# Layer norm, spectral filter with code correction, and 64-expert routed feed-forward

A Trainium2 kernel in raw Bass, and a series of changes to it. Each change is traced through the code, then its result is given.

The kernel normalises 4096 tokens, builds a filter matrix `circ` from a box-counting dimension, corrects code bits, and routes each token over 64 experts; the active experts are compacted into `order` and handled in pairs. The pair loop runs twice, once per half of 2048 tokens, with `HB` equal to 4 blocks of 512; pair 0 is the shared expert from `sw_h` and `sw_l`, and pairs 1 to `n_pairs` are routed. SP loads one pair at a time into the single buffer `raw` and coefficients into `cb[0]` or `cb[1]`; ACT rounds `raw` into `w_h[b]` and DVE writes the remainder into `w_l[b]`, each alternating between two buffers. For each block PE computes gate and up, ACT applies Silu, DVE multiplies, Pool scales by the coefficient, ACT and DVE split the product, and PE accumulates the down product in `y_ps`. Counting semaphores, one set per half in `H`, order all of it.

## The inputs

The reference program's inputs, by name, type and shape:

~~~text
L0_attn_x: float32 [16, 256, 128]
L0_attn_W_el: float32 [128, 24]
L0_attn_b_el: float32 [24]
L0_attn_W_le: float32 [24, 128]
L0_attn_b_le: float32 [128]
L0_ffn_router_w: float32 [64, 128]
L0_ffn_e_bias: float32 [64]
L0_ffn_Wg: float32 [64, 128, 64]
L0_ffn_Wu: float32 [64, 128, 64]
L0_ffn_Wd: float32 [64, 64, 128]
L0_ffn_SWg: float32 [128, 128]
L0_ffn_SWu: float32 [128, 128]
L0_ffn_SWd: float32 [128, 128]
~~~

## The kernel

This version passes the check below.

~~~python
from contextlib import ExitStack
import concourse.bass as bass
from concourse import mybir
ALU = mybir.AluOpType
ACT = mybir.ActivationFunctionType
AX = mybir.AxisListType
F32 = mybir.dt.float32
F32R = mybir.dt.float32r
BF16 = mybir.dt.bfloat16
I32 = mybir.dt.int32
P = 128
D = 128
CODE = 24
CHECK = 12
NE = 64
NG = 8
GE = NE // NG
TOPG = 4
DI = 64
PAIR = 2
NPAIR = NE // PAIR
SCALE = 2.5
LN_EPS = 1e-5
FD_EPS = 1e-10
SCALES = (2, 4, 8, 16, 32)
BIG = 3.0e38
SIG_HALF = 2.0 ** -24
C_IDENT = 0
C_DFT = 128
C_HB = 256
C_WB = 384
C_TRI = 512
C_IOTA = 576
C_KA = 640
C_KA2 = 641
C_EIDX = 642
C_ONE = 643
C_LX = 644
NCONST = 652
def recurrent_block_kernel(nc, x, const, w_el, wle_pad, bel_col, router_t, e_bias, wgu, wd, shared, out):
    T = x.shape[0]
    NT = T // P
    NCH = 4
    CT = NT // NCH
    QT = NT // 4
    BLK = 512
    TB = BLK // P
    NB = T // BLK
    HALF = T // 2
    HB = HALF // BLK
    ND = 2 * HB
    x_rows = x.rearrange("(p j) e -> p (j e)", j=NT)
    out_rows = out.rearrange("(p j) e -> p (j e)", j=NT)
    coef_dram = nc.dram_tensor("coef_by_expert", [NE, T], F32).ap()
    with ExitStack() as ctx:
        def sb(name, shape, dt=F32):
            return ctx.enter_context(nc.sbuf_tensor(name, shape, dt))
        def sem(name):
            return ctx.enter_context(nc.semaphore(name))
        gu_ps = ctx.enter_context(nc.psum_tensor("gu_ps", [P, 4, BLK], F32))
        y_ps = ctx.enter_context(nc.psum_tensor("y_ps", [P, 4, BLK], F32))
        x_sb = sb("x_sb", [P, NT * D])
        cst = sb("cst", [P, NCONST])
        wel_sb = sb("wel_sb", [P, CODE])
        wle_sb = sb("wle_sb", [P, 4 * D])
        bel_sb = sb("bel_sb", [P, 1])
        rt_sb = sb("rt_sb", [P, NE])
        eb_sb = sb("eb_sb", [P, NE])
        bn6 = sb("bn6", [P, NT, 6])
        mv = sb("mv", [P, NT, 2])
        std = sb("std", [P, NT])
        rstd = sb("rstd", [P, NT])
        xn = sb("xn", [P, NT * D])
        xh = sb("xh", [P, T], F32R)
        xl = sb("xl", [P, T], F32R)
        mm = sb("mm", [P, 2, NCH])
        mm2 = sb("mm2", [P, 2])
        mmr = sb("mmr", [P, 2])
        den = sb("den", [1, 2])
        blk = sb("blk", [1, 1024])
        over = sb("over", [1, 1024])
        sums = sb("sums", [1, 8])
        cnt = sb("cnt", [1, 8])
        dim = sb("dim", [1, 4])
        dimc = sb("dimc", [P, 1])
        ang = sb("ang", [P, 12])
        dft_f = sb("dft_f", [P, D])
        circ = sb("circ", [P, D])
        circ_h = sb("circ_h", [P, D], F32R)
        circ_l = sb("circ_l", [P, D], F32R)
        cel_h = sb("cel_h", [P, 4, D], F32R)
        cel_l = sb("cel_l", [P, 4, D], F32R)
        hb_bf = sb("hb_bf", [P, P], BF16)
        wb_bf = sb("wb_bf", [P, P], BF16)
        bits = sb("bits", [P, 2 * BLK], BF16)
        syn = sb("syn", [P, 2 * BLK], BF16)
        pat = sb("pat", [P, 2 * BLK], BF16)
        corr = sb("corr", [P, 2 * BLK], F32R)
        wle_h = sb("wle_h", [P, 4 * D], F32R)
        wle_l = sb("wle_l", [P, 4 * D], F32R)
        s_sb = sb("s_sb", [P, NT * D])
        rt_h = sb("rt_h", [P, NE], F32R)
        rt_l = sb("rt_l", [P, NE], F32R)
        score = sb("score", [P, NT, NE])
        sfc = sb("sfc", [P, CT, NE])
        hi4 = sb("hi4", [P, CT * NG, 4])
        lo4 = sb("lo4", [P, CT * NG, 4])
        hi2 = sb("hi2", [P, CT * NG, 2])
        lo2 = sb("lo2", [P, CT * NG, 2])
        lo2b = sb("lo2b", [P, CT * NG, 2])
        top1 = sb("top1", [P, CT * NG])
        sec1 = sb("sec1", [P, CT * NG])
        sec2 = sb("sec2", [P, CT * NG])
        gsx = sb("gsx", [P, CT, TOPG + NG])
        gtop = sb("gtop", [P, CT, 8])
        gtaken = sb("gtaken", [P, CT, TOPG + NG])
        gmask = sb("gmask", [P, CT * NG])
        masked = sb("masked", [P, CT, NE])
        etop = sb("etop", [P, CT, 8])
        taken = sb("taken", [P, CT, NE])
        anyc = sb("anyc", [P, NCH, NE])
        used = sb("used", [P, NCH, NE])
        wsel = sb("wsel", [P, CT, NE])
        wsum = sb("wsum", [P, CT])
        winv = sb("winv", [P, CT])
        coef = sb("coef", [P, 2, CT, NE])
        coef_t = sb("coef_t", [P, NCH, BLK])
        act_c = sb("act_c", [NE, 1])
        rk = sb("rk", [NE, 6])
        place = sb("place", [NE, NE])
        order = sb("order", [1, NE + 2 * PAIR], I32)
        nact = sb("nact", [1, 1], I32)
        WP = 3 * D
        raw = sb("raw", [P, WP])
        sraw = sb("sraw", [P, WP])
        sw_h = sb("sw_h", [P, WP], F32R)
        sw_l = sb("sw_l", [P, WP], F32R)
        w_h = [sb(f"w_h{b}", [P, WP], F32R) for b in range(2)]
        w_l = [sb(f"w_l{b}", [P, WP], F32R) for b in range(2)]
        cb = [sb(f"cb{b}", [P, HALF]) for b in range(2)]
        ones = sb("ones", [P, BLK])
        sg = [sb(f"sg{b}", [P, BLK]) for b in range(2)]
        mt = [sb(f"mt{b}", [P, BLK]) for b in range(2)]
        ht = [sb(f"ht{b}", [P, BLK]) for b in range(2)]
        hh = [sb(f"hh{b}", [P, BLK], F32R) for b in range(2)]
        hl = [sb(f"hl{b}", [P, BLK], F32R) for b in range(2)]
        res = xn[:, 0:HALF]
        gt = xn[:, HALF:T].rearrange("p (b n) -> p b n", n=BLK)
        ident = cst[:, C_IDENT:C_IDENT + P]
        dft = cst[:, C_DFT:C_DFT + D]
        x_in = [sem(f"x_in{c}") for c in range(NCH)]
        cst_in = sem("cst_in")
        small_in = sem("small_in")
        dve_step = sem("dve_step")
        act_step = sem("act_step")
        pool_step = sem("pool_step")
        var_ready = sem("var_ready")
        std_ready = sem("std_ready")
        xn_ready = sem("xn_ready")
        xt_ready = sem("xt_ready")
        xh_ready = sem("xh_ready")
        xl_ready = sem("xl_ready")
        rt_h_ready = sem("rt_h_ready")
        rt_l_ready = sem("rt_l_ready")
        logit_ready = sem("logit_ready")
        score_ready = sem("score_ready")
        mm_ready = sem("mm_ready")
        mmr_ready = sem("mmr_ready")
        cnt_ready = sem("cnt_ready")
        ln_ready = sem("ln_ready")
        dim_ready = sem("dim_ready")
        dimb_ready = sem("dimb_ready")
        ang_ready = sem("ang_ready")
        sin_ready = sem("sin_ready")
        dftf_ready = sem("dftf_ready")
        circ_ps_ready = sem("circ_ps_ready")
        circ_ready = sem("circ_ready")
        circ_h_ready = sem("circ_h_ready")
        circ_l_ready = sem("circ_l_ready")
        cel_ps_ready = sem("cel_ps_ready")
        cel_h_ready = sem("cel_h_ready")
        cel_l_ready = sem("cel_l_ready")
        zero_ready = sem("zero_ready")
        hbwb_ready = sem("hbwb_ready")
        wle_h_ready = sem("wle_h_ready")
        wle_l_ready = sem("wle_l_ready")
        lat_ready = sem("lat_ready")
        bits_ready = sem("bits_ready")
        syn_ps_ready = sem("syn_ps_ready")
        syn_ready = sem("syn_ready")
        wt_ps_ready = sem("wt_ps_ready")
        corr_ready = sem("corr_ready")
        s_ps_ready = sem("s_ps_ready")
        s_ready = sem("s_ready")
        coef_ready = sem("coef_ready")
        coeft_ps_ready = sem("coeft_ps_ready")
        coeft_ready = sem("coeft_ready")
        coeft_out = [sem(f"coeft_out{c}") for c in range(NCH)]
        used_ready = sem("used_ready")
        used_ps_ready = sem("used_ps_ready")
        active_ready = sem("active_ready")
        rank_ps_ready = sem("rank_ps_ready")
        place_ready = sem("place_ready")
        order_ps_ready = sem("order_ps_ready")
        order_ready = sem("order_ready")
        sw_h_ready = sem("sw_h_ready")
        sw_l_ready = sem("sw_l_ready")
        H = []
        for h in range(2):
            H.append({n: sem(f"{n}_{h}") for n in (
                "raw_in", "cb_in0", "cb_in1", "w_h_ready", "w_l_ready", "g_ready", "u_ready", "silu_ready",
                "m_ready", "h_ready", "hh_ready", "hl_ready", "down_done", "gt_ready", "gback_ready",
                "gs_ready", "res_ready", "res_out")})
        block = ctx.enter_context(nc.Block())
        def tile(buf, j):
            return buf[:, j * D:(j + 1) * D]
        def blocks_of(h, b):
            return slice(h * HALF + b * BLK, h * HALF + (b + 1) * BLK)
        def pairs(n_active):
            return (n_active + 1) // 2
        @block.sync
        def _(sp):
            sp.dma_start(cst[:, :], const).then_inc(cst_in, 16)
            w = CT * D
            for c in range(NCH):
                sp.dma_start(x_sb[:, c * w:(c + 1) * w], x_rows[:, c * w:(c + 1) * w]).then_inc(x_in[c], 16)
            for dst, src in ((rt_sb, router_t), (wel_sb, w_el), (wle_sb, wle_pad), (bel_sb, bel_col), (sraw, shared)):
                sp.dma_start(dst[:, :], src).then_inc(small_in, 16)
            sp.dma_start(eb_sb[:, :], e_bias.to_broadcast([P, NE])).then_inc(small_in, 16)
            by_tile = coef_dram.rearrange("e (c t a p) -> e c t a p", c=NCH, a=2, p=P)
            for c in range(NCH):
                sp.wait_ge(coeft_ready, c + 1)
                for a in range(2):
                    sp.dma_start(by_tile[:, c, :, a, :],
                                 coef_t[a * NE:(a + 1) * NE, c, :].rearrange("e (t p) -> e t p", p=P)
                                 ).then_inc(coeft_out[c], 16)
            for c in range(NCH):
                sp.wait_ge(coeft_out[c], 32)
            sp.wait_ge(order_ready, 3)
            n_pairs = pairs(sp.value_load(nact[0:1, 0:1], min_val=1, max_val=NE))
            def experts(k):
                return [sp.value_load(order[0:1, bass.ds(PAIR * (k - 1) + m, 1)], min_val=0, max_val=NE - 1)
                        for m in range(PAIR)]
            gate_up = raw[:, 0:2 * D].rearrange("p (what m i) -> p m what i", what=2, m=PAIR)
            def load_weights(h, chosen):
                s = H[h]
                for m, e in enumerate(chosen):
                    pick = bass.ds(e, 1)
                    sp.dma_start(gate_up[:, m], wgu[pick].rearrange("a h w i -> (a h) w i")).then_inc(s["raw_in"], 16)
                    sp.dma_start(raw[m * DI:(m + 1) * DI, 2 * D:3 * D],
                                 wd[pick].rearrange("a i h -> (a i) h")).then_inc(s["raw_in"], 16)
            def load_coefs(h, chosen, b):
                for m, e in enumerate(chosen):
                    sp.dma_start(cb[b][m * DI:(m + 1) * DI, :],
                                 coef_dram[bass.ds(e, 1), h * HALF:(h + 1) * HALF].to_broadcast([DI, HALF])
                                 ).then_inc(H[h][f"cb_in{b}"], 16)
            for h in range(2):
                s = H[h]
                chosen = experts(1)
                if h == 1:
                    o = H[0]
                    sp.wait_ge(o["w_l_ready"], n_pairs + 1)
                load_weights(h, chosen)
                if h == 1:
                    sp.wait_ge(o["h_ready"], (n_pairs + 1) * HB)
                    sp.wait_ge(o["cb_in0"], (n_pairs + 2) // 2 * 32)
                    sp.wait_ge(o["cb_in1"], (n_pairs + 1) // 2 * 32)
                load_coefs(h, chosen, 0)
                def load_next(k, b):
                    chosen = experts(k + 1)
                    sp.wait_ge(s["w_l_ready"], k)
                    load_weights(h, chosen)
                    sp.wait_ge(s["h_ready"], k * HB)
                    load_coefs(h, chosen, b)
                load_next(1, 1)
                with sp.Fori(0, NPAIR // 2) as i:
                    for b in range(2):
                        k = i * 2 + (b + 2)
                        with sp.If(k <= n_pairs):
                            load_next(k, b)
                for g in range(HB):
                    sp.wait_ge(s["res_ready"], g + 1)
                    at = slice((h * HALF // BLK + g) * BLK, (h * HALF // BLK + g + 1) * BLK)
                    sp.dma_start(out_rows[:, at], res[:, g * BLK:(g + 1) * BLK]).then_inc(s["res_out"], 16)
            for h in range(2):
                sp.wait_ge(H[h]["res_out"], 16 * HB)
        @block.tensor
        def _(pe):
            def mm3(out_ap, lhs, rhs, start=True):
                (lh, ll), (rh, rl) = lhs, rhs
                pe.matmul(out_ap, ll, rh, start=start, stop=False, skip_group_check=True)
                pe.matmul(out_ap, lh, rl, start=False, stop=False, skip_group_check=True)
                return pe.matmul(out_ap, lh, rh, start=False, stop=True, skip_group_check=True)
            pe.wait_ge(cst_in, 16)
            def transposes(g):
                pe.wait_ge(xn_ready, g // 2 + 1)
                if g >= 4:
                    pe.wait_ge(xl_ready, g - 3)
                for t in range(TB):
                    last = pe.transpose(gu_ps[:, g % 4, t * P:(t + 1) * P], tile(xn, g * TB + t), ident)
                last.then_inc(xt_ready, 1)
            def logits(g):
                pe.wait_ge(xl_ready, g + 1)
                if g == 0:
                    pe.wait_ge(rt_l_ready, 1)
                for t in range(TB):
                    j = g * TB + t
                    at = j % CT * NE
                    last = mm3(y_ps[:, j // CT, at:at + NE], (tile(xh, j), tile(xl, j)), (rt_h[:, :], rt_l[:, :]))
                last.then_inc(logit_ready, 1)
            for g in range(NB + 1):
                if g < NB:
                    transposes(g)
                if g >= 1:
                    logits(g - 1)
            misc = gu_ps[:, 3, :]
            pe.wait_ge(xl_ready, NB)
            pe.wait_ge(dim_ready, 1)
            pe.matmul(misc[:, 0:1], cst[0:1, C_ONE:C_ONE + 1].to_broadcast([1, P]), dim[0:1, 3:4], start=True, stop=True).then_inc(dimb_ready, 1)
            pe.wait_ge(dftf_ready, 1)
            pe.matmul(misc[:, 128:256], dft_f[:, :], dft, start=True, stop=True).then_inc(circ_ps_ready, 1)
            pe.wait_ge(circ_ready, 1)
            pe.matmul(misc[:, 256:256 + CODE], circ[:, :], wel_sb[:, :], start=True, stop=True).then_inc(cel_ps_ready, 1)
            pe.wait_ge(cel_l_ready, 1)
            for c in range(2):
                for q in range(4):
                    at = slice(q * QT * P + c * BLK, q * QT * P + (c + 1) * BLK)
                    o = gu_ps[:, c, :]
                    pe.matmul(o, cel_l[:, q, :], xh[:, at], start=(q == 0), stop=False)
                    pe.matmul(o, cel_h[:, q, :], xl[:, at], start=False, stop=False)
                    last = pe.matmul(o, cel_h[:, q, :], xh[:, at], start=False, stop=(q == 3))
                last.then_inc(lat_ready, 1)
            pe.wait_ge(hbwb_ready, 2)
            for c in range(2):
                pe.wait_ge(bits_ready, c + 1)
                pe.matmul(gu_ps[:, 2 + c, :], hb_bf[:, :], bits[:, c * BLK:(c + 1) * BLK],
                          start=True, stop=True).then_inc(syn_ps_ready, 1)
            for c in range(2):
                pe.wait_ge(syn_ready, c + 1)
                pe.matmul(gu_ps[:, c, :], wb_bf[:, :], syn[:, c * BLK:(c + 1) * BLK],
                          start=True, stop=True).then_inc(wt_ps_ready, 1)
            pe.wait_ge(circ_l_ready, 1)
            pe.wait_ge(wle_l_ready, 1)
            pe.wait_ge(corr_ready, 2)
            for g in range(NB):
                if g >= 4:
                    pe.wait_ge(s_ready, g - 3)
                for t in range(TB):
                    j = g * TB + t
                    q, c = divmod(j, QT)
                    o = gu_ps[:, g % 4, t * D:(t + 1) * D]
                    mm3(o, (tile(xh, j), tile(xl, j)), (circ_h[:, :], circ_l[:, :]))
                    cc = corr[:, c * P:(c + 1) * P]
                    pe.matmul(o, cc, wle_l[:, q * D:(q + 1) * D], start=False, stop=False, skip_group_check=True)
                    last = pe.matmul(o, cc, wle_h[:, q * D:(q + 1) * D], start=False, stop=True,
                                     skip_group_check=True)
                last.then_inc(s_ps_ready, 1)
            for c in range(NCH):
                pe.wait_ge(coef_ready, c + 1)
                pe.wait_ge(score_ready, c + 1)
                for t in range(CT // 2):
                    last = pe.transpose(y_ps[:, c, t * P:(t + 1) * P],
                                        coef[:, c % 2, 2 * t:2 * t + 2, :].rearrange("p t e -> p (t e)"), ident)
                last.then_inc(coeft_ps_ready, 1)
            pe.wait_ge(s_ready, NB)
            pe.wait_ge(used_ready, 1)
            for c in range(NCH):
                last = pe.matmul(misc[0:NE, 0:1], used[:, c, :], cst[:, C_ONE:C_ONE + 1], start=(c == 0),
                                 stop=(c == NCH - 1))
            last.then_inc(used_ps_ready, 1)
            pe.wait_ge(active_ready, 1)
            pe.matmul(misc[0:NE, 8:9], cst[0:NE, C_TRI:C_TRI + NE], act_c[:, :], start=True, stop=True)
            pe.matmul(misc[0:NE, 9:10], cst[0:NE, C_ONE:C_ONE + 1].to_broadcast([NE, NE]), act_c[:, :],
                      start=True, stop=True).then_inc(rank_ps_ready, 1)
            pe.wait_ge(place_ready, 1)
            pe.matmul(misc[0:1, 64:64 + NE], cst[0:NE, C_EIDX:C_EIDX + 1], place[:, :],
                      start=True, stop=True).then_inc(order_ps_ready, 1)
            pe.wait_ge(order_ready, 3)
            pe.wait_ge(coeft_ready, NCH)
            pe.wait_ge(sw_l_ready, 1)
            n_pairs = pairs(pe.value_load(nact[0:1, 0:1], min_val=1, max_val=NE))
            S = (sw_h, sw_l)
            W = [(w_h[b], w_l[b]) for b in range(2)]
            def down(h, n, b, w, first):
                s = H[h]
                pe.wait_ge(s["hl_ready"], n + 1)
                wh, wl = (v[:, 2 * D:3 * D] for v in w)
                mm3(y_ps[:, b, :], (wh, wl), (hh[b % 2][:, :], hl[b % 2][:, :]),
                    start=first).then_inc(s["down_done"], 1)
            def pair(h, k, w, before):
                s = H[h]
                for b in range(HB):
                    n = k * HB + b
                    if not isinstance(n, int) or n >= 2:
                        pe.wait_ge(s["m_ready"], n - 1)
                    at = blocks_of(h, b)
                    for what, name in ((0, "g_ready"), (1, "u_ready")):
                        wh, wl = (v[:, what * D:(what + 1) * D] for v in w)
                        mm3(gu_ps[:, 2 * (b % 2) + what, :], (wh, wl), (xh[:, at], xl[:, at])).then_inc(s[name], 1)
                    if b >= 2:
                        down(h, n - 2, b - 2, w, before is None)
                    elif before is not None:
                        down(h, n - 2, b + 2, before, before is S)
            for h in range(2):
                s = H[h]
                if h == 1:
                    pe.wait_ge(H[0]["gs_ready"], HB)
                pair(h, 0, S, None)
                pe.wait_ge(s["w_l_ready"], 1)
                pair(h, 1, W[0], S)
                with pe.Fori(0, NPAIR // 2) as i:
                    for b in range(2):
                        k = i * 2 + (b + 2)
                        with pe.If(k <= n_pairs):
                            pe.wait_ge(s["w_l_ready"], k)
                            pair(h, k, W[1 - b], W[b])
                last_n = n_pairs * HB
                with pe.If((n_pairs % 2) > 0):
                    down(h, last_n + 2, 2, W[0], False)
                    down(h, last_n + 3, 3, W[0], False)
                with pe.Else():
                    down(h, last_n + 2, 2, W[1], False)
                    down(h, last_n + 3, 3, W[1], False)
                for g in range(HB):
                    pe.wait_ge(s["gt_ready"], g + 1)
                    for t in range(TB):
                        last = pe.transpose(gu_ps[:, g, t * P:(t + 1) * P], gt[:, g, t * P:(t + 1) * P], ident)
                    last.then_inc(s["gback_ready"], 1)
        @block.scalar
        def _(act):
            def chain(ins, count):
                ins.then_inc(act_step, 1)
                act.wait_ge(act_step, count)
            act.wait_ge(small_in, 96)
            act.activation(rt_h[:, :], rt_sb[:, :], ACT.Copy).then_inc(rt_h_ready, 1)
            act.activation(sw_h[:, :], sraw[:, :], ACT.Copy).then_inc(sw_h_ready, 1)
            act.activation(wle_h[:, :], wle_sb[:, :], ACT.Copy).then_inc(wle_h_ready, 1)
            for c in range(NCH):
                act.wait_ge(var_ready, c + 1)
                act.activation(std[:, c * CT:(c + 1) * CT], mv[:, c * CT:(c + 1) * CT, 1], ACT.Sqrt,
                               ).then_inc(std_ready, 1)
            for g in range(NB):
                act.wait_ge(xt_ready, g + 1)
                act.activation(xh[:, g * BLK:(g + 1) * BLK], gu_ps[:, g % 4, :], ACT.Copy).then_inc(xh_ready, 1)
            for c in range(NCH):
                act.wait_ge(logit_ready, 2 * c + 2)
                act.activation(score[:, c * CT:(c + 1) * CT, :].rearrange("p t e -> p (t e)"), y_ps[:, c, :],
                               ACT.Sigmoid).then_inc(score_ready, 1)
            act.wait_ge(cnt_ready, 1)
            act.activation(cnt[0:1, 0:5], sums[0:1, 0:5], ACT.Ln).then_inc(ln_ready, 1)
            act.wait_ge(ang_ready, 1)
            act.activation(ang[:, 6:8], ang[:, 4:6], ACT.Sin).then_inc(sin_ready, 1)
            act.wait_ge(circ_ps_ready, 1)
            act.activation(circ[:, :], gu_ps[:, 3, 128:256], ACT.Copy).then_inc(circ_ready, 1)
            act.wait_ge(circ_ready, 1)
            act.activation(circ_h[:, :], circ[:, :], ACT.Copy).then_inc(circ_h_ready, 1)
            act.wait_ge(cel_ps_ready, 1)
            act.wait_ge(zero_ready, 1)
            for q in range(4):
                last = act.activation(cel_h[:, q, 32 * q:32 * q + CODE], gu_ps[:, 3, 256:256 + CODE], ACT.Copy)
            last.then_inc(cel_h_ready, 1)
            for g in range(NB):
                act.wait_ge(s_ps_ready, g + 1)
                act.activation(s_sb[:, g * BLK:(g + 1) * BLK], gu_ps[:, g % 4, :], ACT.Copy).then_inc(s_ready, 1)
            for c in range(NCH):
                act.wait_ge(coeft_ps_ready, c + 1)
                act.activation(coef_t[:, c, :], y_ps[:, c, :], ACT.Copy).then_inc(coeft_ready, 1)
            act.wait_ge(order_ready, 3)
            n_pairs = pairs(act.value_load(nact[0:1, 0:1], min_val=1, max_val=NE))
            def split_high(h, k, b):
                s = H[h]
                act.wait_ge(s["raw_in"], 64 * k)
                act.activation(w_h[b][:, :], raw[:, :], ACT.Copy).then_inc(s["w_h_ready"], 1)
            def high(h, n, b):
                s = H[h]
                act.wait_ge(s["h_ready"], n + 1)
                if not isinstance(n, int) or n >= 2:
                    act.wait_ge(s["down_done"], n - 1)
                act.activation(hh[b % 2][:, :], ht[b % 2][:, :], ACT.Copy).then_inc(s["hh_ready"], 1)
            def pair(h, k, nxt):
                s = H[h]
                for b in range(HB):
                    n = k * HB + b
                    act.wait_ge(s["g_ready"], n + 1)
                    act.activation(sg[b % 2][:, :], gu_ps[:, 2 * (b % 2), :], ACT.Silu).then_inc(s["silu_ready"], 1)
                    if not isinstance(n, int) or n >= 1:
                        high(h, n - 1, (b - 1) % HB)
                    if b == 2:
                        if not isinstance(k, int) or k >= 2:
                            act.wait_ge(s["down_done"], k * HB)
                        split_high(h, k + 1, nxt)
            for h in range(2):
                s = H[h]
                pair(h, 0, 0)
                pair(h, 1, 1)
                with act.Fori(0, NPAIR // 2) as i:
                    for b in range(2):
                        k = i * 2 + (b + 2)
                        with act.If(k <= n_pairs):
                            pair(h, k, b)
                high(h, n_pairs * HB + (HB - 1), HB - 1)
                act.wait_ge(s["down_done"], (n_pairs + 1) * HB)
                for g in range(HB):
                    act.activation(gt[:, g, :], y_ps[:, g, :], ACT.Silu).then_inc(s["gt_ready"], 1)
        @block.vector
        def _(dve):
            steps = [0]
            def then(ins):
                steps[0] += 1
                ins.then_inc(dve_step, 1)
                dve.wait_ge(dve_step, steps[0])
            dve.memset(cel_h[:, :, :].rearrange("p q c -> p (q c)").bitcast(F32), 0.0)
            dve.memset(order[:, :], 0)
            then(dve.memset(cel_l[:, :, :].rearrange("p q c -> p (q c)").bitcast(F32), 0.0))
            dve.memset(gsx[:, :, :], BIG).then_inc(zero_ready, 1)
            dve.wait_ge(cst_in, 16)
            for c in range(NCH):
                dve.wait_ge(x_in[c], 16)
                tiles = range(c * CT, (c + 1) * CT)
                cs = slice(c * CT, (c + 1) * CT)
                for j in tiles:
                    last = dve.bn_stats(bn6[:, j, :], tile(x_sb, j))
                then(last)
                for j in tiles:
                    last = dve.bn_aggr(mv[:, j, :], bn6[:, j, :])
                then(last)
                then(dve.tensor_scalar(mv[:, cs, 1], mv[:, cs, 1], LN_EPS, None, ALU.add))
                dve.tensor_copy(rstd[:, cs], mv[:, cs, 1]).then_inc(var_ready, 1)
                dve.wait_ge(std_ready, c + 1)
                then(dve.reciprocal(rstd[:, cs], std[:, cs]))
                then(dve.tensor_tensor(std[:, cs], rstd[:, cs], rstd[:, cs], ALU.mult))
                then(dve.tensor_tensor(std[:, cs], std[:, cs], mv[:, cs, 1], ALU.mult))
                then(dve.tensor_scalar(std[:, cs], std[:, cs], -0.5, 1.5, ALU.mult, ALU.add))
                then(dve.tensor_tensor(rstd[:, cs], rstd[:, cs], std[:, cs], ALU.mult))
                for j in tiles:
                    last = dve.tensor_scalar(tile(xn, j), tile(x_sb, j), mv[:, j, 0:1], rstd[:, j:j + 1],
                                             ALU.subtract, ALU.mult)
                last.then_inc(xn_ready, 1)
                if c == 0:
                    dve.wait_ge(rt_h_ready, 1)
                    dve.tensor_tensor(rt_l[:, :], rt_sb[:, :], rt_h[:, :].bitcast(F32), ALU.subtract)\
                       .then_inc(rt_l_ready, 1)
                dve.wait_ge(xn_ready, c + 1)
                w = slice(c * CT * D, (c + 1) * CT * D)
                dve.tensor_reduce(mm[:, 0, c:c + 1], xn[:, w], AX.X, ALU.max)
                last = dve.tensor_reduce(mm[:, 1, c:c + 1], xn[:, w], AX.X, ALU.min)
            then(last)
            then(dve.tensor_reduce(mm2[:, 0:1], mm[:, 0, :], AX.X, ALU.max))
            then(dve.tensor_reduce(mm2[:, 1:2], mm[:, 1, :], AX.X, ALU.min))
            dve.tensor_scalar(mm2[:, 1:2], mm2[:, 1:2], -1.0, None, ALU.mult).then_inc(mm_ready, 1)
            for g in range(NB):
                dve.wait_ge(xh_ready, g + 1)
                at = slice(g * BLK, (g + 1) * BLK)
                dve.tensor_tensor(xl[:, at], gu_ps[:, g % 4, :], xh[:, at].bitcast(F32), ALU.subtract)\
                   .then_inc(xl_ready, 1)
            dve.wait_ge(mmr_ready, 1)
            then(dve.tensor_scalar(den[0:1, 0:1], mmr[0:1, 0:1], mmr[0:1, 1:2], FD_EPS, ALU.add, ALU.add))
            then(dve.reciprocal(den[0:1, 1:2], den[0:1, 0:1]))
            then(dve.tensor_scalar(blk[:, :], xn[0:1, 0:1024], mmr[0:1, 1:2], den[0:1, 1:2], ALU.add, ALU.mult))
            for i, sc in enumerate(SCALES):
                last = dve.tensor_reduce(sums[0:1, i:i + 1], blk[0:1, 0:sc * sc], AX.X, ALU.add)
            then(last)
            for i, sc in enumerate(SCALES):
                last = dve.tensor_scalar(cnt[0:1, i:i + 1], sums[0:1, i:i + 1], 1.0 / (sc * sc), None, ALU.mult)
            then(last)
            for i, sc in enumerate(SCALES):
                then(dve.tensor_scalar(over[0:1, 0:sc * sc], blk[0:1, 0:sc * sc], cnt[0:1, i:i + 1], None, ALU.is_gt))
                then(dve.tensor_reduce(sums[0:1, i:i + 1], over[0:1, 0:sc * sc], AX.X, ALU.add))
            dve.tensor_scalar(sums[0:1, 0:5], sums[0:1, 0:5], 1.0, None, ALU.max).then_inc(cnt_ready, 1)
            dve.wait_ge(ln_ready, 1)
            then(dve.tensor_tensor(sums[0:1, 0:5], cnt[0:1, 0:5], cst[0:1, C_LX:C_LX + 5], ALU.mult))
            then(dve.tensor_reduce(dim[0:1, 0:1], sums[0:1, 0:5], AX.X, ALU.add))
            dve.tensor_scalar(dim[0:1, 3:4], dim[0:1, 0:1], 1.0, 2.0, ALU.max, ALU.min).then_inc(dim_ready, 1)
            dve.wait_ge(dimb_ready, 1)
            then(dve.tensor_copy(dimc[:, :], gu_ps[:, 3, 0:1]))
            dcol, ka, ka2 = dimc[:, 0:1], cst[:, C_KA:C_KA + 1], cst[:, C_KA2:C_KA2 + 1]
            dve.tensor_scalar(ang[:, 0:1], dcol, 0.2, 1.0, ALU.mult, ALU.add)
            dve.tensor_scalar(ang[:, 1:2], dcol, 0.5, 1.0, ALU.mult, ALU.add)
            then(dve.tensor_scalar(ang[:, 2:3], dcol, 0.1, None, ALU.mult))
            dve.tensor_tensor(ang[:, 0:1], ang[:, 0:1], dcol, ALU.mult)
            dve.tensor_tensor(ang[:, 1:2], ang[:, 1:2], ka, ALU.mult)
            then(dve.tensor_tensor(ang[:, 3:4], ang[:, 2:3], ka2, ALU.mult))
            dve.tensor_tensor(ang[:, 8:9], ang[:, 0:1], ang[:, 1:2], ALU.add)
            then(dve.tensor_tensor(ang[:, 9:10], ang[:, 0:1], ka, ALU.subtract))
            then(dve.tensor_tensor(ang[:, 10:11], ang[:, 9:10], ang[:, 3:4], ALU.add))
            dve.tensor_scalar(ang[:, 4:5], ang[:, 8:9], -1.0, 3.14159265358979, ALU.mult, ALU.add)
            dve.tensor_scalar(ang[:, 5:6], ang[:, 10:11], -1.0, 1.5707963267949, ALU.mult, ALU.add)\
               .then_inc(ang_ready, 1)
            dve.wait_ge(sin_ready, 1)
            dve.tensor_scalar(dft_f[:, :], dft, ang[:, 6:7], ang[:, 7:8], ALU.mult, ALU.mult).then_inc(dftf_ready, 1)
            dve.wait_ge(small_in, 96)
            dve.tensor_copy(hb_bf[:, :], cst[:, C_HB:C_HB + P]).then_inc(hbwb_ready, 1)
            dve.tensor_copy(wb_bf[:, :], cst[:, C_WB:C_WB + P]).then_inc(hbwb_ready, 1)
            dve.wait_ge(wle_h_ready, 1)
            dve.tensor_tensor(wle_l[:, :], wle_sb[:, :], wle_h[:, :].bitcast(F32), ALU.subtract).then_inc(wle_l_ready, 1)
            dve.wait_ge(sw_h_ready, 1)
            dve.tensor_tensor(sw_l[:, :], sraw[:, :], sw_h[:, :].bitcast(F32), ALU.subtract).then_inc(sw_l_ready, 1)
            dve.wait_ge(circ_h_ready, 1)
            dve.tensor_tensor(circ_l[:, :], circ[:, :], circ_h[:, :].bitcast(F32), ALU.subtract).then_inc(circ_l_ready, 1)
            dve.wait_ge(cel_h_ready, 1)
            for q in range(4):
                at = slice(32 * q, 32 * q + CODE)
                last = dve.tensor_tensor(cel_l[:, q, at], gu_ps[:, 3, 256:256 + CODE], cel_h[:, q, at].bitcast(F32),
                                         ALU.subtract)
            last.then_inc(cel_l_ready, 1)
            for c in range(2):
                dve.wait_ge(lat_ready, c + 1)
                dve.tensor_scalar(bits[:, c * BLK:(c + 1) * BLK], gu_ps[:, c, :], bel_sb[:, 0:1], SIG_HALF,
                                  ALU.add, ALU.is_gt).then_inc(bits_ready, 1)
            for c in range(2):
                dve.wait_ge(syn_ps_ready, c + 1)
                dve.tensor_scalar(syn[:, c * BLK:(c + 1) * BLK], gu_ps[:, 2 + c, :], 0.5, None, ALU.is_gt)\
                   .then_inc(syn_ready, 1)
            for c in range(2):
                at = slice(c * BLK, (c + 1) * BLK)
                dve.wait_ge(wt_ps_ready, c + 1)
                then(dve.scalar_tensor_tensor(pat[:, at], gu_ps[:, c, :], 3.5, syn[:, at], ALU.is_le, ALU.mult))
                dve.tensor_tensor(corr[:, at], bits[:, at], pat[:, at], ALU.not_equal).then_inc(corr_ready, 1)
            for c in range(NCH):
                sc = score[:, c * CT:(c + 1) * CT, :]
                dve.wait_ge(score_ready, c + 1)
                then(dve.tensor_tensor(sfc[:, :, :], sc, eb_sb[:, :].unsqueeze(1).to_broadcast([P, CT, NE]), ALU.add))
                v = sfc[:, :, :].rearrange("p t (g e) -> p (t g) e", g=NG)
                dve.tensor_tensor(hi4[:, :, :], v[:, :, 0:4], v[:, :, 4:8], ALU.max)
                then(dve.tensor_tensor(lo4[:, :, :], v[:, :, 0:4], v[:, :, 4:8], ALU.min))
                dve.tensor_tensor(hi2[:, :, :], hi4[:, :, 0:2], hi4[:, :, 2:4], ALU.max)
                dve.tensor_tensor(lo2[:, :, :], hi4[:, :, 0:2], hi4[:, :, 2:4], ALU.min)
                then(dve.tensor_tensor(lo2b[:, :, :], lo4[:, :, 0:2], lo4[:, :, 2:4], ALU.max))
                then(dve.tensor_tensor(lo2[:, :, :], lo2[:, :, :], lo2b[:, :, :], ALU.max))
                dve.tensor_tensor(top1[:, :], hi2[:, :, 0], hi2[:, :, 1], ALU.max)
                dve.tensor_tensor(sec1[:, :], hi2[:, :, 0], hi2[:, :, 1], ALU.min)
                then(dve.tensor_tensor(sec2[:, :], lo2[:, :, 0], lo2[:, :, 1], ALU.max))
                then(dve.tensor_tensor(sec1[:, :], sec1[:, :], sec2[:, :], ALU.max))
                then(dve.tensor_tensor(gsx[:, :, TOPG:], top1[:, :].rearrange("p (t g) -> p t g", g=NG),
                                       sec1[:, :].rearrange("p (t g) -> p t g", g=NG), ALU.add))
                for t in range(CT):
                    last = dve.max(gtop[:, t, :], gsx[:, t, :])
                then(last)
                for t in range(CT):
                    last = dve.match_replace(gtaken[:, t, :], gtop[:, t, :], gsx[:, t, :], -BIG)
                then(last)
                then(dve.tensor_scalar(gmask[:, :].rearrange("p (t g) -> p t g", g=NG), gtaken[:, :, TOPG:], -BIG, None,
                                       ALU.is_equal))
                then(dve.tensor_tensor(masked[:, :, :].rearrange("p t (g e) -> p (t g) e", g=NG), v,
                                       gmask[:, :].unsqueeze(2).to_broadcast([P, CT * NG, GE]), ALU.mult))
                for t in range(CT):
                    last = dve.max(etop[:, t, :], masked[:, t, :])
                then(last)
                for t in range(CT):
                    last = dve.match_replace(taken[:, t, :], etop[:, t, :], masked[:, t, :], -BIG)
                then(last)
                dve.tensor_reduce(anyc[:, c, :], taken[:, :, :].rearrange("p t e -> p e t"), AX.X, ALU.min)
                then(dve.scalar_tensor_tensor(wsel[:, :, :], taken[:, :, :], -BIG, sc, ALU.is_equal, ALU.mult))
                then(dve.tensor_reduce(wsum[:, :], wsel[:, :, :], AX.X, ALU.add))
                then(dve.tensor_scalar(wsum[:, :], wsum[:, :], 1e-20, None, ALU.add))
                then(dve.reciprocal(winv[:, :], wsum[:, :]))
                then(dve.tensor_scalar(winv[:, :], winv[:, :], SCALE, None, ALU.mult))
                if c >= 2:
                    dve.wait_ge(coeft_ps_ready, c - 1)
                dve.tensor_tensor(coef[:, c % 2, :, :], wsel[:, :, :],
                                  winv[:, :].unsqueeze(2).to_broadcast([P, CT, NE]), ALU.mult).then_inc(coef_ready, 1)
            dve.tensor_scalar(used[:, :, :], anyc[:, :, :], -BIG, None, ALU.is_equal).then_inc(used_ready, 1)
            misc = gu_ps[:, 3, :]
            dve.wait_ge(used_ps_ready, 1)
            dve.tensor_scalar(act_c[:, :], misc[0:NE, 0:1], 0.5, None, ALU.is_gt).then_inc(active_ready, 1)
            dve.wait_ge(rank_ps_ready, 1)
            then(dve.tensor_copy(rk[:, 0:2], misc[0:NE, 8:10]))
            then(dve.tensor_tensor(rk[:, 2:3], rk[:, 1:2], rk[:, 0:1], ALU.subtract))
            then(dve.tensor_tensor(rk[:, 2:3], rk[:, 2:3], cst[0:NE, C_EIDX:C_EIDX + 1], ALU.add))
            then(dve.tensor_tensor(rk[:, 3:4], rk[:, 0:1], rk[:, 2:3], ALU.subtract))
            then(dve.tensor_tensor(rk[:, 3:4], rk[:, 3:4], act_c[:, :], ALU.mult))
            then(dve.tensor_tensor(rk[:, 4:5], rk[:, 3:4], rk[:, 2:3], ALU.add))
            dve.tensor_scalar(place[:, :], cst[0:NE, C_IOTA:C_IOTA + NE], rk[:, 4:5], None, ALU.is_equal)\
               .then_inc(place_ready, 1)
            dve.tensor_copy(nact[:, :], rk[0:1, 1:2]).then_inc(order_ready, 1)
            dve.wait_ge(order_ps_ready, 1)
            dve.tensor_copy(order[0:1, 0:NE], misc[0:1, 64:64 + NE]).then_inc(order_ready, 1)
            dve.wait_ge(order_ready, 2)
            dve.tensor_copy(dim[0:1, 1:2], dim[0:1, 0:1]).then_inc(order_ready, 1)
            dve.wait_ge(order_ready, 3)
            n_pairs = pairs(dve.value_load(nact[0:1, 0:1], min_val=1, max_val=NE))
            def split_low(h, k, b):
                s = H[h]
                dve.wait_ge(s["w_h_ready"], k)
                dve.tensor_tensor(w_l[b][:, :], raw[:, :], w_h[b][:, :].bitcast(F32), ALU.subtract)\
                   .then_inc(s["w_l_ready"], 1)
            def low(h, n, b):
                s = H[h]
                dve.wait_ge(s["hh_ready"], n + 1)
                dve.tensor_tensor(hl[b % 2][:, :], ht[b % 2][:, :], hh[b % 2][:, :].bitcast(F32), ALU.subtract)\
                   .then_inc(s["hl_ready"], 1)
            def pair(h, k, nxt):
                s = H[h]
                for b in range(HB):
                    n = k * HB + b
                    dve.wait_ge(s["silu_ready"], n + 1)
                    dve.wait_ge(s["u_ready"], n + 1)
                    if not isinstance(n, int) or n >= 2:
                        dve.wait_ge(s["h_ready"], n - 1)
                    dve.tensor_tensor(mt[b % 2][:, :], gu_ps[:, 2 * (b % 2) + 1, :], sg[b % 2][:, :], ALU.mult)\
                       .then_inc(s["m_ready"], 1)
                    if not isinstance(n, int) or n >= 1:
                        low(h, n - 1, (b - 1) % HB)
                    if b == 2:
                        split_low(h, k + 1, nxt)
            for h in range(2):
                s = H[h]
                pair(h, 0, 0)
                pair(h, 1, 1)
                with dve.Fori(0, NPAIR // 2) as i:
                    for b in range(2):
                        k = i * 2 + (b + 2)
                        with dve.If(k <= n_pairs):
                            pair(h, k, b)
                low(h, n_pairs * HB + (HB - 1), HB - 1)
                for g in range(HB):
                    at = slice(g * BLK, (g + 1) * BLK)
                    of = slice(h * HALF + g * BLK, h * HALF + (g + 1) * BLK)
                    dve.wait_ge(s["gback_ready"], g + 1)
                    if h == 1:
                        dve.wait_ge(H[0]["res_out"], 16 * HB)
                    dve.tensor_tensor(res[:, at], gu_ps[:, g, :], s_sb[:, of], ALU.mult).then_inc(s["gs_ready"], 1)
                    dve.wait_ge(s["gs_ready"], g + 1)
                    dve.tensor_tensor(res[:, at], res[:, at], x_sb[:, of], ALU.add).then_inc(s["res_ready"], 1)
        @block.gpsimd
        def _(pool):
            pool.memset(ones[:, :], 1.0).then_inc(pool_step, 1)
            pool.wait_ge(pool_step, 1)
            pool.wait_ge(mm_ready, 1)
            pool.partition_all_reduce(mmr[:, :], mm2[:, :], P, bass.bass_isa.ReduceOp.max).then_inc(mmr_ready, 1)
            pool.wait_ge(order_ready, 3)
            n_pairs = pairs(pool.value_load(nact[0:1, 0:1], min_val=1, max_val=NE))
            def pair(h, k, b_cb):
                s = H[h]
                for b in range(HB):
                    n = k * HB + b
                    pool.wait_ge(s["m_ready"], n + 1)
                    if not isinstance(n, int) or n >= 2:
                        pool.wait_ge(s["hl_ready"], n - 1)
                    if b_cb is None:
                        pool.tensor_tensor(ht[b % 2][:, :], mt[b % 2][:, :], ones[:, :], ALU.mult)\
                            .then_inc(s["h_ready"], 1)
                    else:
                        pool.tensor_tensor(ht[b % 2][:, :], mt[b % 2][:, :], cb[b_cb][:, b * BLK:(b + 1) * BLK],
                                           ALU.mult).then_inc(s["h_ready"], 1)
            for h in range(2):
                s = H[h]
                if h == 1:
                    pool.wait_ge(H[0]["hl_ready"], (n_pairs + 1) * HB)
                pair(h, 0, None)
                pool.wait_ge(s["cb_in0"], 32)
                pair(h, 1, 0)
                with pool.Fori(0, NPAIR // 2) as i:
                    for b in range(2):
                        k = i * 2 + (b + 2)
                        with pool.If(k <= n_pairs):
                            pool.wait_ge(s[f"cb_in{1 - b}"], i * 32 + 32 * (b + 1))
                            pair(h, k, 1 - b)
def _constants():
    import numpy as np
    a = [[1, 1, 1, 0, 1, 1, 1, 0, 0, 0, 1, 1], [1, 1, 0, 1, 1, 1, 0, 0, 0, 1, 1, 0],
         [1, 0, 1, 1, 1, 0, 0, 0, 1, 1, 0, 1], [0, 1, 1, 1, 0, 0, 0, 1, 1, 0, 1, 1],
         [0, 0, 0, 0, 1, 1, 1, 1, 1, 1, 1, 1], [1, 1, 1, 1, 0, 0, 0, 0, 0, 0, 0, 0],
         [0, 0, 0, 0, 1, 1, 1, 1, 0, 0, 0, 0], [1, 1, 0, 0, 1, 1, 0, 0, 1, 1, 0, 0],
         [1, 0, 1, 0, 1, 0, 1, 0, 1, 0, 1, 0], [0, 1, 0, 1, 0, 1, 0, 1, 0, 1, 0, 1],
         [1, 0, 0, 1, 1, 0, 0, 1, 1, 0, 0, 1], [0, 1, 1, 0, 0, 1, 1, 0, 0, 1, 1, 0]]
    check = np.concatenate([np.array(a, np.float32).T, np.eye(CHECK, dtype=np.float32)], axis=1)
    c = np.zeros((P, NCONST), np.float32)
    c[:, C_IDENT:C_IDENT + P] = np.eye(P)
    k, i = np.arange(D)[:, None], np.arange(D)[None, :]
    turn = 2 * np.pi * ((k * i) % D) / D
    amp = np.where((k == 0) | (k == D // 2), np.sqrt(1 / D), np.sqrt(2 / D))
    c[:, C_DFT:C_DFT + D] = amp * np.where(k <= D // 2, np.cos(turn), np.sin(turn))
    for q in range(4):
        r = 32 * q
        c[r:r + CODE, C_HB + r:C_HB + r + CHECK] = check.T
        c[r:r + CHECK, C_WB + r:C_WB + r + CHECK] = 1
    c[:NE, C_TRI:C_TRI + NE] = np.arange(NE)[:, None] < np.arange(NE)[None, :]
    c[:, C_IOTA:C_IOTA + NE] = np.arange(NE)
    ka = np.minimum(np.arange(D), D - np.arange(D)).astype(np.float32) / np.float32(D) + np.float32(1e-8)
    c[:, C_KA] = ka
    c[:, C_KA2] = ka * ka
    c[:NE, C_EIDX] = np.arange(NE)
    c[:, C_ONE] = 1
    lx = np.log(np.array(SCALES, np.float64))
    n = len(SCALES)
    c[:, C_LX:C_LX + n] = -(n * lx - lx.sum()) / (n * (lx * lx).sum() - lx.sum() ** 2)
    return c
def kernel(L0_attn_x, L0_attn_W_el, L0_attn_b_el, L0_attn_W_le, L0_attn_b_le, L0_ffn_router_w, L0_ffn_e_bias,
           L0_ffn_Wg, L0_ffn_Wu, L0_ffn_Wd, L0_ffn_SWg, L0_ffn_SWu, L0_ffn_SWd):
    import numpy as np
    import concourse.bacc as bacc
    from concourse.bass_utils import run_bass_kernel_spmd
    x = np.ascontiguousarray(L0_attn_x)
    wle_pad = np.zeros((P, 4, D), x.dtype)
    bel_col = np.zeros((P, 1), x.dtype)
    for q in range(4):
        wle_pad[32 * q:32 * q + CODE, q] = L0_attn_W_le
        wle_pad[32 * q + CODE, q] = L0_attn_b_le
        bel_col[32 * q:32 * q + CODE, 0] = L0_attn_b_el
        bel_col[32 * q + CODE, 0] = 1
    arrays = {
        "x": x.reshape(-1, D),
        "const": _constants(),
        "w_el": np.ascontiguousarray(L0_attn_W_el),
        "wle_pad": wle_pad.reshape(P, 4 * D),
        "bel_col": bel_col,
        "router_t": np.ascontiguousarray(np.asarray(L0_ffn_router_w).T),
        "e_bias": np.asarray(L0_ffn_e_bias).reshape(1, NE),
        "wgu": np.stack([L0_ffn_Wg, L0_ffn_Wu], axis=2),
        "wd": np.ascontiguousarray(L0_ffn_Wd),
        "shared": np.concatenate([L0_ffn_SWg, L0_ffn_SWu, L0_ffn_SWd], axis=1),
    }
    nc = bacc.Bacc("TRN2", target_bir_lowering=False, num_devices=1)
    args = {n: nc.dram_tensor(f"in_{n}", a.shape, mybir.dt.from_np(a.dtype), kind="ExternalInput").ap()
            for n, a in arrays.items()}
    out = nc.dram_tensor("out_y", arrays["x"].shape, F32, kind="ExternalOutput").ap()
    recurrent_block_kernel(nc, out=out, **args)
    r = run_bass_kernel_spmd(nc, [{f"in_{n}": a for n, a in arrays.items()}], core_ids=[0])
    return r.results[0]["out_y"].reshape(x.shape)
~~~

## The check

Each version is built for the chip and then run in the instruction-level simulator with its race detector on. The run must end, and the outputs must be finite and agree with the reference within bounds. A version can fail by a data race (a PSUM bank conflict among them), a semaphore race, a deadlock, NaN or inf, wrong values, a read of memory that it has not written, or a refusal by the build. The simulator fills memory that was never written with NaN and refuses most reads of bytes that still belong to an earlier tile.

## Change 1, to the kernel above

~~~diff
--- before.py
+++ after.py
@@ -469,7 +469,7 @@
             n_pairs = pairs(act.value_load(nact[0:1, 0:1], min_val=1, max_val=NE))
             def split_high(h, k, b):
                 s = H[h]
-                act.wait_ge(s["raw_in"], 64 * k)
+                act.wait_ge(s["raw_in"], 96 * k)
                 act.activation(w_h[b][:, :], raw[:, :], ACT.Copy).then_inc(s["w_h_ready"], 1)
             def high(h, n, b):
                 s = H[h]
~~~

The change makes `split_high` on the scalar engine wait for `raw_in` to reach `96 * k` instead of `64 * k` before it copies `raw` into `w_h[b]`. Two things are to be checked: whether the DMAs that `load_weights` issues up to that point add `96 * k` to `raw_in`, and whether `load_next` can pass its `w_l_ready` wait without needing that same `split_high`.

`load_weights` loops over two experts and issues two DMAs for each, every one with `.then_inc(s["raw_in"], 16)`. One pair therefore adds 4 × 16 = 64. In the first half SP calls it once before `load_next(1, 1)`, and `load_coefs` adds only to `cb_in0`. `split_high(h, 1, 0)`, called in block 2 of pair 0, now asks for 96. The missing 32 can come only from the second `load_weights`.

That second call stands in `load_next(1, 1)` behind `sp.wait_ge(s["w_l_ready"], k)` with `k` equal to 1. `w_l_ready` is raised only by `split_low`, and its first call waits for `w_h_ready` at 1. `w_h_ready` is raised by the activation that the new wait holds back.

Pair 0 uses the shared weights, so all three engines arrive here. ACT holds with `raw_in` at 64 of 96, DVE with `w_h_ready` at 0 of 1, and SP with `w_l_ready` at 0 of 1. PE stops at `w_l_ready` before pair 1, and Pool lacks the fourth `m_ready`. The circle is closed.

Verdict: it deadlocks.

Result: the version deadlocked.

~~~text
DeadlockException: Deadlock detected!
simulate(): machine quiescent with 8 timeline(s) still parked — deadlock:
  Core 0: ACT waits for SP, SP waits for DVE, DVE waits for ACT.
  The program has branches, so an instruction said to be still to come may never run.
  Core 0: ACT is stuck at I-1674 (Activation, kernel.py:473): raw_in_0 (Sem163) is 64 and must be >= 96. SP I-160 (DMACopy, kernel.py:249) would add 16, but comes 1 instruction after I-3217, where SP is stuck; 11 more instructions would add to it.
  Core 0: SP is stuck at I-3217 (FusedRegOps, just before kernel.py:249): w_l_ready_0 (Sem167) is 0 and must be >= 1. DVE I-2622 (TensorTensor, kernel.py:685) would add 1, but DVE is stuck at it; 3 more instructions would add to it.
[cut]
~~~

## Change 2, to the kernel above

~~~diff
--- before.py
+++ after.py
@@ -37,7 +37,7 @@
 C_ONE = 643
 C_LX = 644
 NCONST = 652
-def recurrent_block_kernel(nc, x, const, w_el, wle_pad, bel_col, router_t, e_bias, wgu, wd, shared, out):
+def recurrent_block_kernel(nc, x, const, w_el, wle_pad, bel_col, router_t, e_bias, wg, wu, wd, shared, out):
     T = x.shape[0]
     NT = T // P
     NCH = 4
@@ -241,37 +241,35 @@
             def experts(k):
                 return [sp.value_load(order[0:1, bass.ds(PAIR * (k - 1) + m, 1)], min_val=0, max_val=NE - 1)
                         for m in range(PAIR)]
-            gate_up = raw[:, 0:2 * D].rearrange("p (what m i) -> p m what i", what=2, m=PAIR)
-            def load_weights(h, chosen):
+            def load_pair(h, chosen, b):
                 s = H[h]
                 for m, e in enumerate(chosen):
                     pick = bass.ds(e, 1)
-                    sp.dma_start(gate_up[:, m], wgu[pick].rearrange("a h w i -> (a h) w i")).then_inc(s["raw_in"], 16)
+                    sp.dma_start(raw[:, m * DI:(m + 1) * DI],
+                                 wg[pick].rearrange("a h i -> (a h) i")).then_inc(s["raw_in"], 16)
+                    sp.dma_start(raw[:, D + m * DI:D + (m + 1) * DI],
+                                 wu[pick].rearrange("a h i -> (a h) i")).then_inc(s["raw_in"], 16)
                     sp.dma_start(raw[m * DI:(m + 1) * DI, 2 * D:3 * D],
                                  wd[pick].rearrange("a i h -> (a i) h")).then_inc(s["raw_in"], 16)
-            def load_coefs(h, chosen, b):
-                for m, e in enumerate(chosen):
                     sp.dma_start(cb[b][m * DI:(m + 1) * DI, :],
-                                 coef_dram[bass.ds(e, 1), h * HALF:(h + 1) * HALF].to_broadcast([DI, HALF])
-                                 ).then_inc(H[h][f"cb_in{b}"], 16)
+                                 coef_dram[pick, h * HALF:(h + 1) * HALF].to_broadcast([DI, HALF])
+                                 ).then_inc(s[f"cb_in{b}"], 16)
             for h in range(2):
                 s = H[h]
                 chosen = experts(1)
                 if h == 1:
                     o = H[0]
                     sp.wait_ge(o["w_l_ready"], n_pairs + 1)
-                load_weights(h, chosen)
-                if h == 1:
                     sp.wait_ge(o["h_ready"], (n_pairs + 1) * HB)
                     sp.wait_ge(o["cb_in0"], (n_pairs + 2) // 2 * 32)
                     sp.wait_ge(o["cb_in1"], (n_pairs + 1) // 2 * 32)
-                load_coefs(h, chosen, 0)
+                load_pair(h, chosen, 0)
                 def load_next(k, b):
                     chosen = experts(k + 1)
+                    used_units = k * HB if isinstance(k, int) else sp.snap(k * HB)
                     sp.wait_ge(s["w_l_ready"], k)
-                    load_weights(h, chosen)
-                    sp.wait_ge(s["h_ready"], k * HB)
-                    load_coefs(h, chosen, b)
+                    sp.wait_ge(s["h_ready"], used_units)
+                    load_pair(h, chosen, b)
                 load_next(1, 1)
                 with sp.Fori(0, NPAIR // 2) as i:
                     for b in range(2):
@@ -316,7 +314,7 @@
             misc = gu_ps[:, 3, :]
             pe.wait_ge(xl_ready, NB)
             pe.wait_ge(dim_ready, 1)
-            pe.matmul(misc[:, 0:1], cst[0:1, C_ONE:C_ONE + 1].to_broadcast([1, P]), dim[0:1, 3:4], start=True, stop=True).then_inc(dimb_ready, 1)
+            pe.matmul(misc[:, 0:1], cst[0:1, C_DFT:C_DFT + P], dim[0:1, 3:4], start=True, stop=True).then_inc(dimb_ready, 1)
             pe.wait_ge(dftf_ready, 1)
             pe.matmul(misc[:, 128:256], dft_f[:, :], dft, start=True, stop=True).then_inc(circ_ps_ready, 1)
             pe.wait_ge(circ_ready, 1)
@@ -469,7 +467,7 @@
             n_pairs = pairs(act.value_load(nact[0:1, 0:1], min_val=1, max_val=NE))
             def split_high(h, k, b):
                 s = H[h]
-                act.wait_ge(s["raw_in"], 64 * k)
+                act.wait_ge(s["raw_in"], 96 * k)
                 act.activation(w_h[b][:, :], raw[:, :], ACT.Copy).then_inc(s["w_h_ready"], 1)
             def high(h, n, b):
                 s = H[h]
@@ -701,7 +699,7 @@
                        .then_inc(s["m_ready"], 1)
                     if not isinstance(n, int) or n >= 1:
                         low(h, n - 1, (b - 1) % HB)
-                    if b == 2:
+                    if b == 3:
                         split_low(h, k + 1, nxt)
             for h in range(2):
                 s = H[h]
@@ -807,7 +805,8 @@
         "bel_col": bel_col,
         "router_t": np.ascontiguousarray(np.asarray(L0_ffn_router_w).T),
         "e_bias": np.asarray(L0_ffn_e_bias).reshape(1, NE),
-        "wgu": np.stack([L0_ffn_Wg, L0_ffn_Wu], axis=2),
+        "wg": np.ascontiguousarray(L0_ffn_Wg),
+        "wu": np.ascontiguousarray(L0_ffn_Wu),
         "wd": np.ascontiguousarray(L0_ffn_Wd),
         "shared": np.concatenate([L0_ffn_SWg, L0_ffn_SWu, L0_ffn_SWd], axis=1),
     }
~~~

The change loads gate, up, down and coefficients in one `load_pair` after both waits, counts `raw_in` by 96, moves `split_low` to `b == 3`, and gives the `dimb_ready` matmul a new left operand. Two things are to be checked: whether the waits around `load_pair`, `split_high` and `split_low` form no cycle, and whether `cst[0:1, C_DFT:C_DFT + P]` leaves `dim` unscaled on every partition.

Six weight DMAs per pair each add 16 to `raw_in`, which gives 96, and the first `load_pair` of half 0 waits for no semaphore in `H`. `load_next` for `k` needs `w_l_ready` at `k`, raised in block 3 of pair `k - 1`, and `h_ready` at `4 * k`, raised by Pool's blocks of pairs 0 to `k - 1`. Those blocks use weights and coefficients of earlier loads. `split_low` in block 3 waits for a `split_high` that ACT issues in block 2. The waits form no cycle.

`_constants` fills rows 0 to 64 of `C_DFT` with `amp` times a cosine. In row 0, `amp` is sqrt(1/128) and the cosine is 1, so `cst[0:1, C_DFT:C_DFT + P]` is 0.0884 in all 128 columns. The matmul contracts over one partition, so each output is 0.0884 times `dim[0:1, 3:4]`.

That value is clamped to 1 to 2, yet `dimc` receives 0.088 to 0.177. `ang[:, 0:1]`, which is d(1 + 0.2d), falls from the range 1.2 to 2.8 to 0.09 to 0.18. `dft_f`, `circ` and `s_sb` follow it: finite, but wrong.

Verdict: it gives wrong values.

Result: the version gave wrong values.

~~~text
output 0 (16, 256, 128): relative error 2.554e-01 (under 2e-2 is asked for); farthest at (9, 88, 80): 18.19567108154297 for 35.34500503540039
~~~

## Change 3, to the kernel above

~~~diff
--- before.py
+++ after.py
@@ -37,7 +37,7 @@
 C_ONE = 643
 C_LX = 644
 NCONST = 652
-def recurrent_block_kernel(nc, x, const, w_el, wle_pad, bel_col, router_t, e_bias, wgu, wd, shared, out):
+def recurrent_block_kernel(nc, x, const, w_el, wle_pad, bel_col, router_t, e_bias, wg, wu, wd, shared, out):
     T = x.shape[0]
     NT = T // P
     NCH = 4
@@ -241,37 +241,34 @@
             def experts(k):
                 return [sp.value_load(order[0:1, bass.ds(PAIR * (k - 1) + m, 1)], min_val=0, max_val=NE - 1)
                         for m in range(PAIR)]
-            gate_up = raw[:, 0:2 * D].rearrange("p (what m i) -> p m what i", what=2, m=PAIR)
-            def load_weights(h, chosen):
+            def load_pair(h, chosen, b):
                 s = H[h]
                 for m, e in enumerate(chosen):
                     pick = bass.ds(e, 1)
-                    sp.dma_start(gate_up[:, m], wgu[pick].rearrange("a h w i -> (a h) w i")).then_inc(s["raw_in"], 16)
+                    sp.dma_start(raw[:, m * DI:(m + 1) * DI],
+                                 wg[pick].rearrange("a h i -> (a h) i")).then_inc(s["raw_in"], 16)
+                    sp.dma_start(raw[:, D + m * DI:D + (m + 1) * DI],
+                                 wu[pick].rearrange("a h i -> (a h) i")).then_inc(s["raw_in"], 16)
                     sp.dma_start(raw[m * DI:(m + 1) * DI, 2 * D:3 * D],
                                  wd[pick].rearrange("a i h -> (a i) h")).then_inc(s["raw_in"], 16)
-            def load_coefs(h, chosen, b):
-                for m, e in enumerate(chosen):
                     sp.dma_start(cb[b][m * DI:(m + 1) * DI, :],
-                                 coef_dram[bass.ds(e, 1), h * HALF:(h + 1) * HALF].to_broadcast([DI, HALF])
-                                 ).then_inc(H[h][f"cb_in{b}"], 16)
+                                 coef_dram[pick, h * HALF:(h + 1) * HALF].to_broadcast([DI, HALF])
+                                 ).then_inc(s[f"cb_in{b}"], 16)
             for h in range(2):
                 s = H[h]
                 chosen = experts(1)
                 if h == 1:
                     o = H[0]
                     sp.wait_ge(o["w_l_ready"], n_pairs + 1)
-                load_weights(h, chosen)
-                if h == 1:
                     sp.wait_ge(o["h_ready"], (n_pairs + 1) * HB)
                     sp.wait_ge(o["cb_in0"], (n_pairs + 2) // 2 * 32)
                     sp.wait_ge(o["cb_in1"], (n_pairs + 1) // 2 * 32)
-                load_coefs(h, chosen, 0)
+                load_pair(h, chosen, 0)
                 def load_next(k, b):
                     chosen = experts(k + 1)
+                    sp.wait_ge(s["h_ready"], k * HB)
                     sp.wait_ge(s["w_l_ready"], k)
-                    load_weights(h, chosen)
-                    sp.wait_ge(s["h_ready"], k * HB)
-                    load_coefs(h, chosen, b)
+                    load_pair(h, chosen, b)
                 load_next(1, 1)
                 with sp.Fori(0, NPAIR // 2) as i:
                     for b in range(2):
@@ -469,7 +466,7 @@
             n_pairs = pairs(act.value_load(nact[0:1, 0:1], min_val=1, max_val=NE))
             def split_high(h, k, b):
                 s = H[h]
-                act.wait_ge(s["raw_in"], 64 * k)
+                act.wait_ge(s["raw_in"], 96 * k)
                 act.activation(w_h[b][:, :], raw[:, :], ACT.Copy).then_inc(s["w_h_ready"], 1)
             def high(h, n, b):
                 s = H[h]
@@ -701,7 +698,7 @@
                        .then_inc(s["m_ready"], 1)
                     if not isinstance(n, int) or n >= 1:
                         low(h, n - 1, (b - 1) % HB)
-                    if b == 2:
+                    if b == 3:
                         split_low(h, k + 1, nxt)
             for h in range(2):
                 s = H[h]
@@ -807,7 +804,8 @@
         "bel_col": bel_col,
         "router_t": np.ascontiguousarray(np.asarray(L0_ffn_router_w).T),
         "e_bias": np.asarray(L0_ffn_e_bias).reshape(1, NE),
-        "wgu": np.stack([L0_ffn_Wg, L0_ffn_Wu], axis=2),
+        "wg": np.ascontiguousarray(L0_ffn_Wg),
+        "wu": np.ascontiguousarray(L0_ffn_Wu),
         "wd": np.ascontiguousarray(L0_ffn_Wd),
         "shared": np.concatenate([L0_ffn_SWg, L0_ffn_SWu, L0_ffn_SWd], axis=1),
     }
~~~

The change splits `wgu` into `wg` and `wu`, loads weights and coefficients in one `load_pair` after both waits, raises the `raw_in` step to 96, and moves `split_low` to `b == 3`. Two things are to be checked: whether `raw_in` reaches `96 * k` exactly when all weight DMAs of `k` pairs have landed, and whether `h_ready` can reach `k * HB` without the weights that `load_next` holds back.

`load_pair` issues `wg`, `wu` and `wd` for each of two experts, six DMAs of 16 on `raw_in`; the coefficient DMAs count on `cb_in0` or `cb_in1`. The next `load_pair` stands behind `w_l_ready` at `k`, raised by the `split_low` that waited for `w_h_ready` at `k`, which follows `raw_in` at `96 * k`. So when `split_high` waits for `96 * k`, at most `96 * k` has been issued, and the count needs every one of the six. Gate lands at column `64 * m` and up at `128 + 64 * m`, the columns that `gate_up` named.

`h_ready` at `4 * k` counts Pool's blocks of pairs 0 to `k - 1`. Their weights and `cb` contents came from loads already made, and ACT has passed `split_high` for `k` by then. `load_next` holds back only pair `k + 1`, which PE first needs before `pair(h, k + 1, ...)`.

DVE calls `split_low` for `k` in block 3 of pair `k - 1`, after its last product there, so `w_l_ready` reaches `k` as well. From `k` 2 on, pair `k + 1` shares `cb[b]` with pair `k - 1`, whose four reads that `h_ready` count covers. `load_next(1, 1)` fills `cb[1]`, which no earlier pair of that half reads, and half 1 begins behind the full `h_ready` count of `H[0]`.

Verdict: it passes the check.

Result: the version passed the check.

## Change 4, on top of change 3

~~~diff
--- before.py
+++ after.py
@@ -259,8 +259,8 @@
                 chosen = experts(1)
                 if h == 1:
                     o = H[0]
+                    sp.wait_ge(o["h_ready"], (n_pairs + 1) * HB)
                     sp.wait_ge(o["w_l_ready"], n_pairs + 1)
-                    sp.wait_ge(o["h_ready"], (n_pairs + 1) * HB)
                     sp.wait_ge(o["cb_in0"], (n_pairs + 2) // 2 * 32)
                     sp.wait_ge(o["cb_in1"], (n_pairs + 1) // 2 * 32)
                 load_pair(h, chosen, 0)
@@ -466,7 +466,7 @@
             n_pairs = pairs(act.value_load(nact[0:1, 0:1], min_val=1, max_val=NE))
             def split_high(h, k, b):
                 s = H[h]
-                act.wait_ge(s["raw_in"], 96 * k)
+                act.wait_ge(s["raw_in"], 64 * k)
                 act.activation(w_h[b][:, :], raw[:, :], ACT.Copy).then_inc(s["w_h_ready"], 1)
             def high(h, n, b):
                 s = H[h]
~~~

The change swaps the `h_ready` and `w_l_ready` waits at the start of the second half and makes `split_high` wait for `raw_in` at `64 * k` instead of `96 * k`. Two things are to be checked: whether both swapped waits still guard `raw` and `cb` before `load_pair`, and whether `raw_in` at `64 * k` means that every DMA into `raw` for pair `k` has landed.

At the start of half 1, the `h_ready` and `w_l_ready` waits on `H[0]` both stand above `load_pair(h, chosen, 0)` on SP, and both counters only rise. Pool has then finished every block of half 0, and DVE has made all `n_pairs + 1` low splits, so `cb` and `raw` have been read. Their order changes nothing.

`load_pair` puts six DMAs on `raw_in`: `wg`, `wu`, `wd` for `m` 0, then the same for `m` 1, 6 × 16 = 96. `split_high` for `k` equal to 1 asks for 64, so any four full completions, or partial ones adding up to 64, release it. The Trainium skill's page "DMA: Bandwidth & Descriptors" says that a DMA's engines finish independently and an intermediate count does not tell which bytes have landed.

With the first four complete, up for `m` 1 in `raw[:, 192:256]` and down in `raw[64:128, 256:384]` can still be in flight while ACT copies all of `raw`. At `k` 3 the wait asks for 192, which two earlier pairs already supply. Pair 0 meets the fault first, as a wait with several possible sets of increments, and a chip could read wrong weights too.

Verdict: it fails with a semaphore race.

Result: the version failed with a semaphore race.

~~~text
SemaphoreRace: Activation (I-1626) waits for semaphore $163 raw_in_0 >= 64, which can be met by SP (I-111) (incremented it to 16), SP (I-112) (incremented it to 32), SP (I-113) (incremented it to 48), SP (I-123) (incremented it to 64) and also by SP (I-113) (incremented it to 48), SP (I-123) (incremented it to 64), SP (I-124) (incremented it to 80), SP (I-125) (incremented it to 96): on hardware the wait may pass after either.
~~~

## Change 5, on top of change 3

~~~diff
--- before.py
+++ after.py
@@ -259,8 +259,8 @@
                 chosen = experts(1)
                 if h == 1:
                     o = H[0]
+                    sp.wait_ge(o["h_ready"], (n_pairs + 1) * HB)
                     sp.wait_ge(o["w_l_ready"], n_pairs + 1)
-                    sp.wait_ge(o["h_ready"], (n_pairs + 1) * HB)
                     sp.wait_ge(o["cb_in0"], (n_pairs + 2) // 2 * 32)
                     sp.wait_ge(o["cb_in1"], (n_pairs + 1) // 2 * 32)
                 load_pair(h, chosen, 0)
@@ -698,7 +698,7 @@
                        .then_inc(s["m_ready"], 1)
                     if not isinstance(n, int) or n >= 1:
                         low(h, n - 1, (b - 1) % HB)
-                    if b == 3:
+                    if b == 2:
                         split_low(h, k + 1, nxt)
             for h in range(2):
                 s = H[h]
~~~

The change swaps the `h_ready` and `w_l_ready` waits at the start of the second half and moves `split_low` from `b == 3` to `b == 2`. Two things are to be checked: whether the load that `split_low` awaits through `w_h_ready` needs no later vector work of the same pair, and whether both swapped waits are met before `load_pair` overwrites `raw` and `cb[0]`.

DVE in block 2 of pair `k` now waits for `w_h_ready` at `k + 1`. ACT raises it in its own block 2 after `raw_in` reaches `96 * (k + 1)`, and SP issues that load after `h_ready` at `4 * k` and `w_l_ready` at `k`. Block `4 * k - 1` on Pool needs `m_ready` at `4 * k` and `hl_ready` at `4 * k - 2`; DVE made both in pair `k - 1`, as it did `split_low` for `k`. ACT, before `split_high`, needs `h_ready` at `4 * k + 2` and `down_done` at `4 * k`, which rest on DVE's blocks 0 and 1 of pair `k`. Nothing in the chain lies behind DVE's wait.

For half 1, SP waits for `h_ready` at `(n_pairs + 1) * HB`, then `w_l_ready` at `n_pairs + 1`, then both `cb_in` counts, and only then calls `load_pair`. Pool runs pairs 0 to `n_pairs` and DVE makes `n_pairs + 1` low splits, so both totals are reached. The counters never fall, so all four conditions hold together when `raw` and `cb[0]` are overwritten.

Verdict: it passes the check.

Result: the version passed the check.
